# A change to a kernel

A Trainium2 kernel in raw Bass. Each change is traced through the code before it is run; then its result is given, and at the end why.

## The inputs

From the reference program:

~~~python
kernel_name = 'mk_adj_preln_d2_adj_64_d6db37'
_drawn_inputs = setup_inputs
def setup_inputs(seed: int = 0):
    np.random.seed(seed)
    _w = jnp.asarray
    def _rec_inputs():
        import jax
        import jax.numpy as jnp
        _gk = jax.random.key(seed)
        x = -0.0005207 + 1.001 * jax.random.normal(jax.random.fold_in(_gk, 1), (16, 1024, 64), jnp.float32)
        _w = (1.0 + jnp.arange(1024, dtype=jnp.float32)) ** -0.5
        _w = _w / _w.mean()
        _pij = jnp.clip(0.00390625 * _w[:, None] * _w[None, :], 0.0, 1.0)
        _a = jax.random.uniform(jax.random.fold_in(_gk, 2), (16, 1024, 1024)) < _pij
        _a = jnp.logical_or(_a, jnp.eye(1024, dtype=bool))
        _af = _a.astype(jnp.float32)
        _af = _af * jax.random.uniform(jax.random.fold_in(_gk, 3), (16, 1024, 1024), jnp.float32, 0.05, 1)
        adj = _af
        _nm = jnp.ones((16, 1024), dtype=bool)
        nodemask = _nm
        return x, adj, nodemask
    x, adj, nodemask = _rec_inputs()
    def _L0_gnn_setup():
        import jax, jax.numpy as jnp
        import numpy as np
        key = jax.random.key(seed)
        k1, k2 = jax.random.split(key)
        B, N, D = (8, 4096, 64)
        x = jax.random.normal(k1, (B, N, D), dtype=jnp.float32)
        A = jax.random.uniform(k2, (B, N, N), dtype=jnp.float32)
        return {'x': x, 'A': A}
    _L0_gnn_all = _L0_gnn_setup()
    _L0_gnn_in = {k: v for k, v in _L0_gnn_all.items() if k in ()}
    del _L0_gnn_all
    def _L1_gnn_setup():
        import jax, jax.numpy as jnp
        import numpy as np
        B, N, C, H = (8, 512, 64, 128)
        T, K = (10, 2)
        TAUS = (0.25, 0.5, 0.75)
        WTS = (0.25, 0.5, 0.25)
        EPS_GIN = 0.0
        AVG_DEG = 32.0
        key = jax.random.key(seed)
        ks = jax.random.split(key, 6)
        x = jax.random.normal(ks[0], (B, N, C), jnp.float32)
        u = jax.random.uniform(ks[1], (B, N, N))
        a = u < AVG_DEG / N
        adj = jnp.maximum(a, jnp.swapaxes(a, 1, 2)).astype(jnp.float32)
        mask = jax.random.bernoulli(ks[2], 0.9, (B, N))
        W1 = jax.random.normal(ks[3], (C, H), jnp.float32) / np.float32(np.sqrt(C))
        b1 = jnp.zeros((H,), jnp.float32)
        W2 = jax.random.normal(ks[4], (H, C), jnp.float32) / np.float32(np.sqrt(H))
        b2 = jnp.zeros((C,), jnp.float32)
        return {'x': x, 'adj': adj, 'mask': mask, 'W1': W1, 'b1': b1, 'W2': W2, 'b2': b2}
    _L1_gnn_all = _L1_gnn_setup()
    _L1_gnn_in = {k: v for k, v in _L1_gnn_all.items() if k in ('W1', 'b1', 'W2', 'b2', )}
    del _L1_gnn_all
    return {
        "x": x,
        "adj": adj,
        "nodemask": nodemask,
        "L1_gnn_W1": _L1_gnn_in["W1"],
        "L1_gnn_b1": _L1_gnn_in["b1"],
        "L1_gnn_W2": _L1_gnn_in["W2"],
        "L1_gnn_b2": _L1_gnn_in["b2"],
    }
def setup_inputs(seed=0):
    import zlib
    import numpy as np
    out = dict(_drawn_inputs(seed))
    spreads = {'L1_gnn_b1': (0.0, 0.1), 'L1_gnn_b2': (0.0, 0.1)}
    factors = {}
    for name, (base, spread) in spreads.items():
        noise = np.random.default_rng([zlib.crc32(name.encode()), seed]).standard_normal(out[name].shape)
        drawn = base * np.exp(spread * noise) if base else spread * noise
        out[name] = jnp.asarray(drawn.astype(out[name].dtype))
    for name, factor in factors.items():
        out[name] = (out[name] * factor).astype(out[name].dtype)
    return out
~~~

## The kernel

This version passes the check below. Parts that the changes do not touch are left out, as marked.

~~~python
from contextlib import ExitStack
import concourse.bass as bass
from concourse import mybir
ALU = mybir.AluOpType
ACT = mybir.ActivationFunctionType
F32 = mybir.dt.float32
F16 = mybir.dt.float16
I32 = mybir.dt.int32
AX = mybir.AxisListType.X
B, N, C, H = 16, 1024, 64, 128
P = 128
T = N // P
NP = B // 2
# ... lines 14 to 33 stand in the diff
class Token:
    def __init__(self, lane):
        self.lane, self.used, self.value = lane, False, None
class DmaToken:
    def __init__(self, sem, value):
        self.sem, self.value, self.used = sem, value, True
class Lane:
    def __init__(self, sem):
        self.sem, self.ops = sem, []
    def do(self, fn, *waits):
        t = Token(self)
        for w in waits:
            if w is not None:
                w.used = True
        self.ops.append((fn, [w for w in waits if w is not None], t))
        return t
    def count(self):
        n = 0
        for _, _, t in self.ops:
# ... lines 53 to 55 left out
    def issue(self, eng):
        seen = {}
        for fn, waits, t in self.ops:
            for w in waits:
                sem = w.sem if isinstance(w, DmaToken) else w.lane.sem
                if seen.get(id(sem), 0) < w.value:
# ... lines 62 to 81 left out
def program(nc, x_d, adj_d, mask_d, w1_d, b1_d, w2_d, b2_d, cf_d, ch_d, out_d):
    with ExitStack() as ctx:
        def sb(name, shape, dt=F32):
            return ctx.enter_context(nc.sbuf_tensor(name, shape, dt))
        def sem(name):
            return ctx.enter_context(nc.semaphore(name))
        banks = {k: ctx.enter_context(nc.psum_tensor("ps" + k, [P, 512], F32))
                 for k in ("T0", "T1", "L", "S0", "S1", "G0", "G1", "M")}
        X = sb("X", [P, 2, 2, T, C])
        H0A = sb("H0A", [P, 2 * T, C + 1])
        XC = sb("XC", [P, 2 * T, C])
        H1 = sb("H1", [P, T, 2, C])
        HL = sb("HL", [P, 2, 2, T, C], F16)
        NADJ = 4
        ADJ = sb("ADJ", [P, NADJ, N])
        ADJT = sb("ADJT", [P, 2, 4, P])
        OHB = sb("OHB", [P, 16384], F16)
# ... lines 99 to 115 stand in the diff
        W1 = sb("W1", [P, H])
        W2 = sb("W2", [P, C])
        B1 = sb("B1", [P, 1])
        B2 = sb("B2", [1, C])
        MU8 = sb("MU8", [P, P], mybir.dt.uint8)
        MKF = SL[:, 0, 0:128]
        MK = sb("MK", [P, B * T])
# ... lines 123 to 128 stand in the diff
        s_adj = [sem(f"s_adj{i}") for i in range(NADJ)]
        s_x = [sem(f"s_x{i}") for i in range(2)]
        s_out = [sem(f"s_out{i}") for i in range(2)]
        s_c = sem("s_c")
        f_p, f_d, f_l = sem("f_p"), sem("f_d"), sem("f_l")
        idf = CF[:, CF_ID:CF_ID + P]
        def dma(dst, src, sm, value, *waits):
            SP.do(lambda e: Done(e.dma_start(dst, src).then_inc(sm, 16)), *waits)
# ... lines 137 to 141 left out
        def const(dst, src):
            nonlocal n_c
            n_c += 16
            return dma(dst, src, s_c, n_c)
        const(CF[:, :], cf_d)
        const(CH[:, :, :], ch_d)
        const(W1[0:C, :], w1_d)
        const(W1[C:P, :], w1_d)
        const(W2[:, :], w2_d)
        const(B1[:, :], b1_d.rearrange("(h o) -> h o", o=1))
# ... lines 152 to 158 stand in the diff
        free = {k: None for k in banks}
        free["M"] = t_mk
        adj_n, adj_free = 0, [None] * NADJ
        at_free = [None, None]
        st = {"T": 0, "S": 0, "G": 0, "AT": 0}
        def ring(kind):
            k = f"{kind}{st[kind] % 2}"
            st[kind] += 1
# ... lines 167 to 173 stand in the diff
            sums, mean, var, sd, rs = (ST[:, i, :] for i in range(5))
            bc = lambda v: v.unsqueeze(2).to_broadcast([P, 2 * T, C])
            sq = H0A[:, :, 0:C] if tag == 0 else H1[:, :, :, :].rearrange("p t b c -> p (t b) c")
            a = DV.do(lambda e: e.tensor_reduce(sums, src, AX, ALU.add), *waits)
            a = DV.do(lambda e: e.tensor_scalar(mean, sums, 1.0 / C, None, ALU.mult), a)
            a = DV.do(lambda e: e.tensor_tensor(XC[:, :, :], src, bc(mean), ALU.subtract), a)
            a = DV.do(lambda e: e.tensor_tensor(sq, XC[:, :, :], XC[:, :, :], ALU.mult), a)
            a = DV.do(lambda e: e.tensor_reduce(var, sq, AX, ALU.add), a)
            a = AC.do(lambda e: e.activation(sd, var, ACT.Sqrt, bias=CF[:, CF_EPS:CF_EPS + 1],
                                             scale=1.0 / C), a, c_all)
            a = DV.do(lambda e: e.reciprocal(rs, sd), a)
            for i, o in enumerate(outs):
                r = ST[:, 4, T * i:T * i + T].unsqueeze(2).to_broadcast([P, T, C])
                xc = XC[:, T * i:T * i + T, :]
                last = DV.do(lambda e, o=o, r=r, xc=xc: e.scalar_tensor_tensor(
                    out=o, in0=xc, scalar=0.0, in1=r, op0=ALU.max, op1=ALU.mult), a)
            return last
        def load_x(g):
            sl = g % 2
            t = None
            for i in range(2):
                t = dma(X[:, sl, i], x_d[2 * g + i].rearrange("(t p) c -> p t c", p=P), s_x[sl],
                        32 * (g // 2) + 16 * (i + 1), x_free[sl])
            x_ready[g] = t
# ... lines 198 to 205 stand in the diff
            yield
            for b in range(2):
                t_cum = []
                t_nei = []
                for t in range(T):
                    bt = 2 * g + b
                    k = adj_n % NADJ
                    adj_n += 1
                    got = dma(ADJ[:, k, :], adj_d[bt, t * P:t * P + P, :], s_adj[k],
                              16 * ((adj_n - 1) // NADJ + 1), *(adj_free[k] or ()))
# ... lines 216 to 225 stand in the diff
                        tok.get("oh_read") if b == 0 else tok.get("nei_read"))
                    t_cum.append(d3)
                    for hf in range(2):
                        bk = ring("T")
                        for j in range(4):
                            c0 = (4 * hf + j) * P
                            tp = PE.do(lambda e, bk=bk, j=j, a=a, c0=c0: e.transpose(
                                banks[bk][:, j * P:j * P + P], a[:, c0:c0 + P], idf),
                                got, c_all, free[bk] if j == 0 else None)
                        i2 = st["AT"] % 2
                        st["AT"] += 1
                        ev = AC.do(lambda e, bk=bk, i2=i2: e.activation(
                            ADJT[:, i2], banks[bk][:, :].rearrange("p (k n) -> p k n", n=P), ACT.Copy),
                            tp, at_free[i2])
                        free[bk] = ev
                        for j in range(4):
                            kt = 4 * hf + j
                            mm = PE.do(lambda e, i2=i2, j=j, kt=kt, b=b, t=t: e.matmul(
                                banks["L"][:, 65 * (t % 4):65 * (t % 4) + 65], ADJT[:, i2, j, :],
# ... lines 245 to 298 left out
                nd = POS[:, b]
                for k in range(T):
                    for ch in range(2):
                        bk = ring("S")
                        def score(e, bk=bk, k=k, ch=ch):
                            o = banks[bk]
                            for j in range(4):
# ... lines 306 to 312 left out
                                if t == k:
                                    e.matmul(oj, CH[:, CH_ID, :], CH[:, CH_ID, :], start=False,
                                             stop=False, skip_group_check=True)
                            return e.matmul(o[:, :], CH[:, CH_NEG, :],
                                            CUM[:, k * N + 512 * ch:k * N + 512 * ch + 512],
                                            start=False, stop=True, skip_group_check=True)
                        w = PE.do(score, t_rem, t_nei[-1], free[bk])
                        ndc = nd[:, k, 512 * ch:512 * ch + 512]
                        free[bk] = AC.do(lambda e, ndc=ndc, bk=bk: e.activation(ndc, banks[bk][:, :],
                                                                              ACT.Relu), w,
                                         tok.get("pos_read"))
                    if k % 4 == 3:
                        yield
                tok["nei_read"] = w
                t_nd = free[bk]
                for ch in range(2):
                    bk = ring("S")
                    cs = slice(512 * ch, 512 * ch + 512)
                    def total(e, bk=bk, cs=cs, nd=nd):
                        for k in range(T):
                            m = e.matmul(banks[bk][:, :], CH[:, CH_ONE, :], nd[:, k, cs],
# ... lines 334 to 348 stand in the diff
                            bias=CF[:, CF_BIASQ + q:CF_BIASQ + q + 1]), w, tok.get("rq_read"))
                    free[bk] = r
                    for q in range(3):
# ... lines 352 to 363 stand in the diff
                        bk = ring("S")
                        cs = slice(512 * ch, 512 * ch + 512)
                        def place(e, bk=bk, k=k, cs=cs, nd=nd):
                            for j in range(k + 1):
                                m = e.matmul(banks[bk][:, :], CH[:, CH_PRE if j == k else CH_ONE, :],
                                             nd[:, j, cs], start=(j == 0), stop=(j == k))
                            return m
                        w = PE.do(place, t_nd, free[bk])
                        free[bk] = AC.do(lambda e, k=k, cs=cs, bk=bk, nd=nd: e.activation(
                            nd[:, k, cs], banks[bk][:, :], ACT.Copy), w)
# ... lines 374 to 383 stand in the diff
            yield
            for i in range(2):
                h1, hi, lo = H1[:, :, i, :], HL[:, 0, i], HL[:, 1, i]
                w = AC.do(lambda e, h1=h1, hi=hi: e.activation(hi, h1, ACT.Copy, scale=HSCALE), t_h1,
                          tok.get("oh_read"))
# ... lines 389 to 411 stand in the diff
            io = SL[:, 6:8, :].rearrange("p a n -> p (a n)")[:, 0:N]
            u = SL[:, 8:10, :].rearrange("p a n -> p (a n)")[:, 0:N]
            u2 = SL[:, 10:12, :].rearrange("p a n -> p (a n)")[:, 0:N]
            def on_pe(e):
                flag = e.value_load(any_ap)
                with e.If(flag):
                    with e.Fori(0, N // 2) as i:
                        f = e.value_load(fl_ap[:, bass.ds(i, 1)])
                        with e.If(f):
                            for _ in range(2):
                                e.wait_ge(f_d, 1)
                                e.sem_clear(f_d)
                                for k in range(T):
                                    gb = (g0, g1)[k // 4]
                                    for b in range(2):
                                        mm = e.matmul(gb[C * b:C * b + C, (k % 4) * P:(k % 4) * P + P],
                                                      COL[:, b, k, :].to_broadcast([P, C]),
                                                      CH[:, CH_ID, :], start=(k % 4 == 0),
                                                      stop=(k % 4 == 3), skip_group_check=True)
                                mm.then_inc(f_p, 1)
                return e.nop()
            def on_dve(e):
                def link(ins):
                    ins.then_inc(f_l, 1)
                    e.wait_ge(f_l, 1)
# ... lines 437 to 442 stand in the diff
                        f = e.value_load(fl_ap[:, bass.ds(i, 1)])
                        with e.If(f):
                            for odd in range(2):
                                for b in range(2):
                                    link(e.tensor_copy(COL[:, b], POS[:, b, :, bass.ds(i * 2 + odd, 1)]))
                                e.sem_inc(f_d, 1)
                                e.wait_ge(f_p, 1)
                                e.sem_clear(f_p)
# ... lines 451 to 456 stand in the diff
                                    c3 = cur.rearrange("q (n o) -> q n o", o=1)
                                    n3 = nxt.rearrange("q (n o) -> q n o", o=1)
                                    a0, a1, ar = stage_views(c3, p, k)
                                    b0, b1, br = stage_views(n3, p, k)
                                    link(e.tensor_tensor(b0, a0, a1, ALU.min))
                                    link(e.tensor_tensor(b1, a0, a1, ALU.max))
                                    if ar is not None:
# ... lines 464 to 473 stand in the diff
                                    link(e.tensor_tensor(u, u, u2, ALU.min))
                                    link(e.tensor_scalar(u, u, 1.0, 0.0, ALU.add, ALU.max))
                                    link(e.scalar_tensor_tensor(out=wt, in0=u, scalar=WTS[q], in1=wt,
                                                                op0=ALU.mult, op1=ALU.add))
                                link(e.tensor_tensor(nxt, cur, wt, ALU.mult))
# ... lines 479 to 494 stand in the diff
            pass
        def gather(ci, lane0, w, d0, nd, my):
            n0 = CLASSES[ci][0] + lane0
            c = Chunk()
            c.cols = w * nd
# ... lines 500 to 506 stand in the diff
                    .rearrange("p (k c) -> p k c", k=T)
                ps = POS[:, b, :, n0:n0 + w]
                waits = (tok["pos", b], oh_free[r], tok["nei_read"])
                if ci == 0:
                    for k4 in range(2):
                        ov = oh[:, 4 * k4:4 * k4 + 4, :].rearrange("p k (d n) -> p k d n", n=w)
                        pv = ps[:, 4 * k4:4 * k4 + 4, :].unsqueeze(2).to_broadcast([P, 4, nd, w])
                        iv = CH[:, CH_IOTA, d0:d0 + nd].unsqueeze(1).unsqueeze(3)\
                            .to_broadcast([P, 4, nd, w])
                        for kk in range(4):
                            t = DV.do(lambda e, ov=ov, pv=pv, iv=iv, kk=kk: e.tensor_tensor(
                                ov[:, kk], pv[:, kk], iv[:, kk], ALU.is_equal), *waits, c_all)
                else:
                    for j in range(nd):
                        t = DV.do(lambda e, oh=oh, ps=ps, j=j, d=d0 + j, w=w: e.tensor_scalar(
                            oh[:, :, j * w:j * w + w], ps, float(N + 1 + d), None, ALU.is_equal), *waits)
                ohs.append(oh)
            def mms(e):
                for k in range(T):
                    for part in range(2):
                        for b in range(2):
                            m = e.matmul(banks[bk][C * b:C * b + C, 0:c.cols], HL[:, part, b, k, :],
                                         ohs[b][:, k, :], start=(k == 0 and part == 0),
                                         stop=(k == T - 1 and part == 1), skip_group_check=True)
                return m
            c.mm = PE.do(mms, t, tok["hl"], free[bk])
            oh_free[r] = c.mm
# ... lines 534 to 598 stand in the diff
            w = n1 - n0
# ... lines 600 to 606 stand in the diff
                free[bk] = t
# ... lines 608 to 629 stand in the diff
                layer = t
            my["sorted", 3] = (loc, layer)
            my["spare"] = [a for a, _ in spare]
        def weigh_last(my):
# ... lines 634 to 651 stand in the diff
                        t = DV.do(lambda e, zc=zc, n=n, lane0=lane0: e.tensor_tensor(
                            zc, banks["M"][:, n - 256 - lane0:n - lane0], H1T[:, n:n + 256], ALU.add), s_)
                    free["M"] = t
                    yield
            my["z1"] = t
        def finish(g, my):
# ... lines 658 to 664 stand in the diff
            tok["red_read"] = t
            any_ap = ANY[0:1, g:g + 1].bitcast(I32)
            def patch(e):
                def link(ins):
                    ins.then_inc(f_l, 1)
                    e.wait_ge(f_l, 1)
                    e.sem_clear(f_l)
                flag = e.value_load(any_ap)
# ... lines 673 to 687 stand in the diff
            for b in range(2):
                bm = "M"
                for ch in range(2):
                    bk = ring("S")
                    w = PE.do(lambda e, b=b, ch=ch, bk=bk: e.matmul(
                        banks[bk][:, :], W1[C * b:C * b + C, :], z[ch][C * b:C * b + C, :], start=True,
                        stop=True), t_z, free[bk])
                    a = AC.do(lambda e, bk=bk, ch=ch: e.activation(hid[ch], banks[bk][:, :], ACT.Relu,
                                                                  bias=B1[:, 0:1]), w, hr[ch], t_z)
                    free[bk] = a
                    def second(e, ch=ch, bm=bm):
                        for j in range(4):
                            o = banks[bm][:, (4 * ch + j) * C:(4 * ch + j) * C + C]
                            e.matmul(o, hid[ch][:, j * P:j * P + P], W2[:, :], start=(ch == 0 and j == 0),
                                     stop=False, skip_group_check=True)
                            m = e.matmul(o, CF[0:1, CF_ONE:CF_ONE + P], B2[0:1, :], start=False,
                                         stop=(ch == 1 and j == 3), skip_group_check=True)
                        return m
                    y = PE.do(second, a, free[bm])
                    hr[ch] = y
                mk = MK[:, (2 * g + b) * T:(2 * g + b) * T + T].unsqueeze(2).to_broadcast([P, T, C])
                tv = tmp.rearrange("p (t c) -> p t c", c=C)
                t = DV.do(lambda e, tv=tv, mk=mk, bm=bm: e.tensor_tensor(
                    tv, banks[bm][:, :].rearrange("p (t c) -> p t c", c=C), mk, ALU.mult), y,
                    tok.get("tmp_read"), t_z)
                free[bm] = t
                xv = X[:, sl, b]
                t = PO.do(lambda e, tv=tv, xv=xv: e.tensor_tensor(xv, xv, tv, ALU.add), t)
                tok["tmp_read"] = t
                out_n[sl] += 16
# ... lines 718 to 772 stand in the diff
        @block.tensor
        def _(e):
            PE.issue(e)
        @block.scalar
        def _(e):
            AC.issue(e)
        @block.vector
        def _(e):
            DV.issue(e)
        @block.gpsimd
        def _(e):
            PO.issue(e)
        @block.sync
        def _(e):
# ... lines 787 to 789 left out
def constants():
# ... lines 791 to 798 left out
    for i, (_, _, slots) in enumerate(CLASSES):
        cf[:, CF_CAP + i] = -slots
    cf[:, CF_ONE:CF_ONE + P] = 1.0
    ch = np.zeros((P, 7, P), np.float16)
# ... lines 803 to 810 left out
def kernel(x, adj, nodemask, L1_gnn_W1, L1_gnn_b1, L1_gnn_W2, L1_gnn_b2):
# ... lines 812 to 815 left out
    cf, ch = constants()
# ... lines 817 to 820 left out
    arrays, args = {}, []
    for name, a in given.items():
        a = np.ascontiguousarray(a)
        arrays[f"in_{name}"] = a
        args.append(nc.dram_tensor(f"in_{name}", a.shape, mybir.dt.from_np(a.dtype),
# ... lines 826 to 830 left out
~~~

## The check

Each version is built for the chip and then run in the instruction-level simulator with its race detector on. The run must end, and the outputs must be finite and agree with the reference within bounds. A version can fail by a data race, a semaphore race, a deadlock, NaN or inf, wrong values, a read of memory that it has not written, or a refusal by the build. The simulator fills memory that was never written with NaN and refuses most reads of bytes that still belong to an earlier tile.

## Change 1, to the kernel above

~~~diff
--- before.py
+++ after.py
@@ -14,20 +14,19 @@
 TAUS = (0.25, 0.5, 0.75)
 WTS = (0.25, 0.5, 0.25)
 HSCALE = 4096.0
-PAD = 65536.0
 BIG = 1.0e9
 NOMATCH = 9999.0
-CLASSES = [(0, 8, 128), (8, 80, 32), (80, 256, 16), (256, 1024, 12)]
-NET12 = [
-    [(0, 8), (1, 7), (2, 6), (3, 11), (4, 10), (5, 9)],
-    [(0, 1), (2, 5), (3, 4), (6, 9), (7, 8), (10, 11)],
-    [(0, 2), (1, 6), (5, 10), (9, 11)],
-    [(0, 3), (1, 2), (4, 6), (5, 7), (8, 11), (9, 10)],
-    [(1, 4), (3, 5), (6, 8), (7, 10)],
-    [(1, 3), (2, 5), (6, 9), (8, 10)],
-    [(2, 3), (4, 5), (6, 7), (8, 9)],
-    [(4, 6), (5, 7)],
-    [(3, 4), (5, 6), (7, 8)],
+PREP = 33
+CLASSES = [(0, 8, 128), (8, 80, 32), (80, 256, 16), (256, 1024, 11)]
+NET11 = [
+    [(0, 9), (1, 6), (2, 4), (3, 7), (5, 8)],
+    [(0, 1), (3, 5), (4, 10), (6, 9), (7, 8)],
+    [(1, 3), (2, 5), (4, 7), (8, 10)],
+    [(0, 4), (1, 2), (3, 7), (5, 9), (6, 8)],
+    [(0, 1), (2, 6), (4, 5), (7, 8), (9, 10)],
+    [(2, 4), (3, 6), (5, 7), (8, 9)],
+    [(1, 2), (3, 4), (5, 6), (7, 8)],
+    [(2, 3), (4, 5), (6, 7)],
 ]
 CF_ID, CF_BIASQ, CF_WQ, CF_EPS, CF_CAP, CF_ONE, CF_N = 0, 128, 131, 134, 135, 139, 267
 (CH_ID, CH_NEG, CH_PRE, CH_ONE, CH_OFF, CH_IOTA, CH_SEL) = range(7)
@@ -99,17 +98,18 @@
         NEI = OHB[:, 0:8192]
         CUM = OHB[:, 8192:16384]
         POS = sb("POS", [P, 2, T, N], F16)
-        NSL = 16
+        NSL = 15
         SL = sb("SL", [P, NSL, 768])
         SA = sb("SA", [P, 16 * 176])
         SB = sb("SB", [P, 16 * 176])
         RED = sb("RED", [P, 256])
-        NVN = sb("NVN", [P, N])
-        COEF = sb("COEF", [P, 2, N], F16)
+        SZ = sb("SZ", [P, 1024])
+        COEF = sb("COEF", [P, 2, 2, N], F16)
         RQ = sb("RQ", [P, 3, 512], F16)
         H1T = sb("H1T", [P, N])
         ZF = sb("ZF", [P, N])
-        FL = sb("FL", [1, 2, N], F16)
+        FL = sb("FL", [1, N], F16)
+        FLO = sb("FLO", [1, 512], F16)
         ANY = sb("ANY", [1, NP])
         CF = sb("CF", [P, CF_N])
         CH = sb("CH", [P, 7, P], F16)
@@ -123,6 +123,7 @@
         ST = sb("ST", [P, 6, 2 * T])
         SK = sb("SK", [P, 8, T])
         FB = sb("FB", [P, 4])
+        MARK = sb("MARK", [P, 1])
         COL = sb("COL", [P, 2, T, 1], F16)
         s = {k: sem("s_" + k) for k in ("pe", "act", "dve", "pool", "sp")}
         PE, AC, DV, PO, SP = (Lane(s[k]) for k in ("pe", "act", "dve", "pool", "sp"))
@@ -152,7 +153,6 @@
         const(B2[:, :], b2_d.rearrange("(o c) -> o c", o=1))
         c_all = const(MU8[:, :], mask_d.rearrange("b (t p) -> (b t) p", p=P))
         t_one = DV.do(lambda e: e.memset(H0A[:, :, C:C + 1], 1.0))
-        t_zf = DV.do(lambda e: e.memset(ZF[:, :], 0.0))
         t = DV.do(lambda e: e.tensor_copy(MKF, MU8[:, :]), c_all)
         t = PE.do(lambda e: e.transpose(banks["M"][:, 0:P], MKF, idf), t, c_all)
         t_mk = DV.do(lambda e: e.tensor_copy(MK[:, :], banks["M"][:, 0:P]), t)
@@ -167,7 +167,6 @@
             return k
         tok = {}
         oh_free = [None, None]
-        pending = {}
         x_ready, x_free = {}, {0: None, 1: None}
         out_n = [0, 0]
         def layernorm_relu(src, outs, waits, tag):
@@ -198,8 +197,6 @@
         def prepare(g):
             nonlocal adj_n
             sl = g % 2
-            if g == 0:
-                load_x(0)
             xs = X[:, sl].rearrange("p b t c -> p (b t) c")
             t_h0 = layernorm_relu(xs, [H0A[:, T * i:T * i + T, 0:C] for i in range(2)],
                                   [x_ready[g], t_one, tok.get("h0_read"), tok.get("xc_read")], 0)
@@ -216,10 +213,11 @@
                     a = ADJ[:, k, :]
                     nei = NEI[:, t * N:t * N + N]
                     nd0 = nei[:, t * P:t * P + P]
-                    d = DV.do(lambda e, nei=nei, a=a: e.tensor_scalar(nei, a, 0.0, None, ALU.is_gt),
-                              got, tok.get("oh_read") if b == 0 else tok.get("nei_read"))
-                    d2 = DV.do(lambda e, nd0=nd0: e.tensor_tensor(nd0, nd0, CH[:, CH_OFF, :], ALU.mult),
-                               d, c_all)
+                    d = AC.do(lambda e, nei=nei, a=a: e.activation(nei, a, ACT.Sign), got,
+                              tok.get("oh_read") if b == 0 else tok.get("nei_read"))
+                    d2 = AC.do(lambda e, nei=nei: e.activation(nei, nei, ACT.Relu), d)
+                    d2 = PO.do(lambda e, nd0=nd0: e.tensor_tensor(nd0, nd0, CH[:, CH_OFF, :], ALU.mult),
+                               d2, c_all)
                     t_nei.append(d2)
                     d3 = DV.do(lambda e, t=t, nei=nei: e.tensor_tensor_scan(
                         CUM[:, t * N:t * N + N], nei, nei, 0.0, ALU.add, ALU.max), d2,
@@ -334,15 +332,17 @@
                                          start=(k == 0), stop=(k == T - 1))
                         return m
                     w = PE.do(total, t_nd, free[bk])
-                    hs = slice(C * b, C * b + C)
-                    AC.do(lambda e, bk=bk, cs=cs, hs=hs: e.activation(
-                        NVN[hs, cs], banks[bk][hs, :], ACT.Copy, scale=-PAD), w, tok.get("nvn_read"))
+                    fl = FL[0:1, cs] if b == 0 else FLO[0:1, :]
                     for i, (n0, n1, d) in enumerate(CLASSES):
-                        lo, hi = max(n0, 512 * ch), min(n1, 512 * ch + 512)
+                        lo, hi = max(n0 - 512 * ch, 0), min(n1 - 512 * ch, 512)
                         if lo < hi:
-                            AC.do(lambda e, bk=bk, lo=lo, hi=hi, i=i, ch=ch, b=b: e.activation(
-                                FL[0:1, b, lo:hi], banks[bk][0:1, lo - 512 * ch:hi - 512 * ch], ACT.Relu,
-                                bias=CF[0:1, CF_CAP + i:CF_CAP + i + 1]), w, tok.get("fl_read"))
+                            f = AC.do(lambda e, bk=bk, lo=lo, hi=hi, i=i, fl=fl: e.activation(
+                                fl[:, lo:hi], banks[bk][0:1, lo:hi], ACT.Relu,
+                                bias=CF[0:1, CF_CAP + i:CF_CAP + i + 1]), w, *tok.get("fl_read", ()))
+                    if b == 1:
+                        f = PO.do(lambda e, cs=cs: e.tensor_tensor(FL[0:1, cs], FL[0:1, cs], FLO[0:1, :],
+                                                                   ALU.add), f)
+                        tok["fl_read"] = (f,)
                     for q in range(3):
                         r = AC.do(lambda e, bk=bk, q=q: e.activation(
                             RQ[:, q, :], banks[bk][:, :], ACT.Abs, scale=TAUS[q],
@@ -352,12 +352,12 @@
                         r = AC.do(lambda e, q=q: e.activation(
                             RQ[:, q, :], RQ[:, q, :], ACT.Relu, scale=-WTS[q],
                             bias=CF[:, CF_WQ + q:CF_WQ + q + 1]), free[bk])
-                    co = COEF[:, b, cs]
+                    co = COEF[:, sl, b, cs]
                     r = PO.do(lambda e, co=co: e.tensor_tensor(co, RQ[:, 0, :], RQ[:, 1, :], ALU.add), r,
-                              tok.get("coef_read"))
+                              tok.get(("coef_read", sl)))
                     r = PO.do(lambda e, co=co: e.tensor_tensor(co, co, RQ[:, 2, :], ALU.add), r)
                     tok["rq_read"] = r
-                    tok["coef", b] = r
+                    tok["coef", sl, b] = r
                 yield
                 for k in reversed(range(T)):
                     for ch in range(2):
@@ -374,10 +374,7 @@
                     if k % 4 == 0:
                         yield
                 tok["pos", b] = free[bk]
-            w = PO.do(lambda e: e.tensor_tensor(FL[:, 0, :], FL[:, 0, :], FL[:, 1, :], ALU.add),
-                      tok["pos", 1])
-            tok["any"] = DV.do(lambda e, g=g: e.tensor_reduce(ANY[0:1, g:g + 1], FL[:, 0, :], AX, ALU.add),
-                               w)
+            tok["any"] = DV.do(lambda e, g=g: e.tensor_reduce(ANY[0:1, g:g + 1], FL[:, :], AX, ALU.add), f)
             xs = X[:, sl].rearrange("p b t c -> p (b t) c")
             t_h1 = layernorm_relu(xs, [H1[:, :, i, :] for i in range(2)], [t_x1, tok.get("h1_read")], 1)
             tok["xc_read"] = t_h1
@@ -389,23 +386,23 @@
                 w = DV.do(lambda e, h1=h1, hi=hi, lo=lo: e.scalar_tensor_tensor(
                     out=lo, in0=h1, scalar=HSCALE, in1=hi, op0=ALU.mult, op1=ALU.subtract), w)
             tok["hl"] = w
+            tok["h1"] = t_h1
+            yield
+        def turn(g):
             for hf in range(2):
                 bk = ring("T")
                 for j in range(4):
                     h1 = H1[:, 4 * hf + j].rearrange("p b c -> p (b c)")
                     tp = PE.do(lambda e, bk=bk, j=j, h1=h1: e.transpose(
-                        banks[bk][:, j * P:j * P + P], h1, idf), t_h1, free[bk] if j == 0 else None)
+                        banks[bk][:, j * P:j * P + P], h1, idf), tok["h1"], free[bk] if j == 0 else None)
                 free[bk] = AC.do(lambda e, bk=bk, hf=hf: e.activation(
                     H1T[:, 512 * hf:512 * hf + 512], banks[bk][:, :], ACT.Copy), tp, tok.get("h1t_read"))
             tok["h1_read"] = tp
             tok["h1t"] = free[bk]
-            if g + 1 < NP:
-                load_x(g + 1)
-            yield
         def overflow(g, my):
             g0, g1 = banks["G0"], banks["G1"]
             any_ap = ANY[0:1, g:g + 1].bitcast(I32)
-            fl_ap = FL[0:1, 0, :].bitcast(I32)
+            fl_ap = FL[0:1, :].bitcast(I32)
             va, vb = SL[:, 0:2, :].rearrange("p a n -> p (a n)")[:, 0:N], \
                 SL[:, 2:4, :].rearrange("p a n -> p (a n)")[:, 0:N]
             wt = SL[:, 4:6, :].rearrange("p a n -> p (a n)")[:, 0:N]
@@ -437,6 +434,7 @@
                     e.sem_clear(f_l)
                 flag = e.value_load(any_ap)
                 with e.If(flag):
+                    link(e.memset(ZF[:, :], -BIG))
                     link(e.memset(u, 1.0))
                     link(e.tensor_tensor_scan(io, u, u, 0.0, ALU.add, ALU.max))
                     with e.Fori(0, N // 2) as i:
@@ -451,6 +449,10 @@
                                 for j, gb in enumerate((g0, g1)):
                                     link(e.tensor_scalar(va[:, 512 * j:512 * j + 512], gb[:, :], 1024.5,
                                                          BIG, ALU.is_lt, ALU.mult))
+                                link(e.tensor_scalar(u, va, 0.5 * BIG, None, ALU.is_gt))
+                                link(e.tensor_reduce(FB[:, 3:4], u, AX, ALU.add))
+                                link(e.tensor_scalar(FB[:, 0:1], FB[:, 3:4], -1.0, float(N), ALU.mult,
+                                                     ALU.add))
                                 link(e.tensor_tensor(va, va, H1T[:, :], ALU.max))
                                 cur, nxt = va, vb
                                 for p, k in merge_stages(N):
@@ -464,10 +466,9 @@
                                         link(e.tensor_copy(br, ar))
                                     cur, nxt = nxt, cur
                                 nv = FB[:, 0:1]
-                                link(e.tensor_copy(nv, NVN[:, bass.ds(i * 2 + odd, 1)]))
                                 link(e.memset(wt, 0.0))
                                 for q in range(3):
-                                    link(e.tensor_scalar(FB[:, 1:2], nv, -TAUS[q] / PAD, 1.0 - TAUS[q],
+                                    link(e.tensor_scalar(FB[:, 1:2], nv, TAUS[q], 1.0 - TAUS[q],
                                                          ALU.mult, ALU.add))
                                     link(e.tensor_scalar(u, io, FB[:, 1:2], None, ALU.subtract))
                                     link(e.tensor_scalar(u2, u, -1.0, None, ALU.mult))
@@ -479,16 +480,16 @@
                                 link(e.tensor_reduce(FB[:, 2:3], nxt, AX, ALU.add))
                                 link(e.tensor_tensor(ZF[:, bass.ds(i * 2 + odd, 1)], FB[:, 2:3],
                                                      H1T[:, bass.ds(i * 2 + odd, 1)], ALU.add))
-                return e.nop()
-            my["any_pe"] = PE.do(on_pe, tok["any"], tok["pos", 0], tok["pos", 1], free["G0"], free["G1"],
+                return e.memset(MARK[:, :], 0.0)
+            PE.do(on_pe, tok["any"], tok["pos", 0], tok["pos", 1], free["G0"], free["G1"],
                                  c_all)
-            my["zf"] = DV.do(on_dve, tok["any"], tok["h1t"], t_zf, my["any_pe_wait"], tok.get("sl_read"),
-                             *tok.get("last_dve", ()))
+            my["zf"] = DV.do(on_dve, tok["any"], tok["h1t"], tok.get("mark"), *tok.get("sl_read", ()))
+            tok["mark"] = my["zf"]
         def chunks_of(ci):
             n0, n1, d = CLASSES[ci]
             w = n1 - n0
             if ci == 3:
-                return [(0, 512, j, 1) for j in range(d)] + [(512, 256, j, 2) for j in range(0, d, 2)]
+                return [(0, 512, j, 1) for j in range(d)] + [(512, 256, j, min(2, d - j)) for j in range(0, d, 2)]
             per = 512 // w
             return [(0, w, j, min(per, d - j)) for j in range(0, d, per)]
         class Chunk:
@@ -500,7 +501,6 @@
             r = st["OH"] = (st.get("OH", -1) + 1) % 2
             c.bk = ring("G")
             bk = c.bk
-            take_up(bk)
             ohs = []
             for b in range(2):
                 oh = OHB[:, (2 * r + b) * 4096:(2 * r + b) * 4096 + T * c.cols]\
@@ -534,65 +534,55 @@
             tok["oh_last"] = c.mm
             c.args = (ci, lane0, w, d0, nd)
             return c
-        def evacuate(c, slot, *waits):
-            ci, lane0, w, d0, nd = c.args
-            n0 = CLASSES[ci][0] + lane0
-            for j in range(nd):
-                t = DV.do(lambda e, j=j, w=w, n0=n0, d=d0 + j, bk=c.bk: e.scalar_tensor_tensor(
-                    out=slot(d)[:, lane0:lane0 + w], in0=NVN[:, n0:n0 + w], scalar=PAD * (d + 1),
-                    in1=banks[bk][:, j * w:j * w + w], op0=ALU.add, op1=ALU.max), c.mm, *waits)
-            free[c.bk] = t
-            return t
-        def take_up(bk):
-            if bk in pending:
-                pending.pop(bk)()
-        def gather_all(ci, slot, my, *waits):
+        def gather_all(ci, put, my, *waits):
             for a in chunks_of(ci):
                 c = gather(ci, *a, my)
-                def up(c=c):
-                    my["ev", ci] = evacuate(c, slot, *waits)
-                take_up("G1" if c.bk == "G0" else "G0")
-                pending[c.bk] = up
+                for dst, src in put(c.cols, *a):
+                    t = AC.do(lambda e, dst=dst, src=src, bk=c.bk: e.activation(
+                        dst, banks[bk][:, src], ACT.Copy), c.mm, *waits)
+                free[c.bk] = t
                 yield
-            take_up(c.bk)
+            my["ev", ci] = t
         def batcher(ci, my):
             n0, n1, d = CLASSES[ci]
             w = n1 - n0
-            cur, nxt = (v[:, 0:d * w].rearrange("p (d n) -> p d n", n=w) for v in (SA, SB))
+            cur, nxt = (v[:, 0:d * w].rearrange("p (d n) -> p d n", n=w) for v in (SZ if ci == 0 else SA, SB))
             t = my["ev", ci]
             for p, k in merge_stages(d):
                 a0, a1, ar = stage_views(cur, p, k)
                 b0, b1, br = stage_views(nxt, p, k)
                 wb = (t, tok.get("sb_read"))
-                t = DV.do(lambda e, b0=b0, a0=a0, a1=a1: e.tensor_tensor(b0, a0, a1, ALU.min), *wb)
-                t = DV.do(lambda e, b1=b1, a0=a0, a1=a1: e.tensor_tensor(b1, a0, a1, ALU.max), *wb)
+                t = DV.do(lambda e, b0=b0, a0=a0, a1=a1: e.tensor_tensor(b0, a0, a1, ALU.max), *wb)
+                t = DV.do(lambda e, b1=b1, a0=a0, a1=a1: e.tensor_tensor(b1, a0, a1, ALU.min), *wb)
                 if ar is not None:
                     t = DV.do(lambda e, br=br, ar=ar: e.tensor_copy(br, ar), *wb)
                 cur, nxt = nxt, cur
                 yield
+            tok["sb_read"] = t
             my["sorted", ci] = (cur, t)
-        def coef_rows(ci, lane0, w, d0, nd):
+        def coef_rows(my, ci, lane0, w, d0, nd):
             n0 = CLASSES[ci][0] + lane0
             bk = ring("G")
-            take_up(bk)
+            co = COEF[:, my["sl"]]
             def mms(e):
-                for b in range(2):
-                    o = banks[bk][C * b:C * b + C, 0:w * nd]
-                    if ci == 0:
-                        ov = o.rearrange("p (d n) -> p d n", n=w)
-                        for n in range(w):
-                            m = e.matmul(ov[:, :, n], COEF[:, b, n0 + n:n0 + n + 1].to_broadcast([P, C]),
+                oo = [banks[bk][C * b:C * b + C, 0:w * nd] for b in range(2)]
+                if ci == 0:
+                    ov = [o.rearrange("p (d n) -> p d n", n=w) for o in oo]
+                    for n in range(w):
+                        for b in range(2):
+                            m = e.matmul(ov[b][:, :, n], co[:, b, n0 + n:n0 + n + 1].to_broadcast([P, C]),
                                          CH[:, CH_SEL, d0:d0 + nd], start=(n == 0), stop=(n == w - 1),
                                          skip_group_check=True)
-                    else:
-                        for j in range(nd):
-                            m = e.matmul(o[:, j * w:j * w + w],
+                else:
+                    for j in range(nd):
+                        for b in range(2):
+                            m = e.matmul(oo[b][:, j * w:j * w + w],
                                          CH[:, CH_SEL, d0 + j:d0 + j + 1].to_broadcast([P, C]),
-                                         COEF[:, b, n0:n0 + w], start=(j == 0), stop=(j == nd - 1),
+                                         co[:, b, n0:n0 + w], start=(j == 0), stop=(j == nd - 1),
                                          skip_group_check=True)
                 return m
-            t = PE.do(mms, tok["coef", 0], tok["coef", 1], free[bk], c_all)
-            tok["coef_last"] = t
+            t = PE.do(mms, tok["coef", my["sl"], 0], tok["coef", my["sl"], 1], free[bk], c_all)
+            tok["coef_read", my["sl"]] = t
             return bk, t
         def weigh(ci, my):
             n0, n1, d = CLASSES[ci]
@@ -600,7 +590,7 @@
             cur, t = my["sorted", ci]
             flat = cur.rearrange("p d n -> p (d n)")
             for lane0, w_, d0, nd in chunks_of(ci):
-                bk, mm = coef_rows(ci, lane0, w_, d0, nd)
+                bk, mm = coef_rows(my, ci, lane0, w_, d0, nd)
                 v = flat[:, d0 * w:(d0 + nd) * w]
                 t = DV.do(lambda e, v=v, bk=bk, n=nd * w: e.tensor_tensor(v, v, banks[bk][:, 0:n], ALU.mult),
                           t, mm)
@@ -608,22 +598,23 @@
                 yield
             r = DV.do(lambda e: e.tensor_reduce(RED[:, n0:n1], cur.rearrange("p d n -> p n d"), AX, ALU.add),
                       t, tok.get("red_read"))
-            tok["sb_read"] = r
+            if ci == 1:
+                tok["sb_read"] = r
             my["red", ci] = r
             yield
         def network(my):
-            loc = list(range(12))
-            spare = [(i, None) for i in range(12, NSL)]
+            loc = list(range(11))
+            spare = [(i, None) for i in range(11, NSL)]
             layer = my["ev", 3]
-            for level in NET12:
+            for level in NET11:
                 t = None
                 for i, j in level:
                     (la, lb) = loc[i], loc[j]
                     (s1, r1), (s2, r2) = spare.pop(0), spare.pop(0)
                     DV.do(lambda e, la=la, lb=lb, s1=s1: e.tensor_tensor(SL[:, s1, :], SL[:, la, :],
-                                                                        SL[:, lb, :], ALU.min), layer, r1)
+                                                                        SL[:, lb, :], ALU.max), layer, r1)
                     t = DV.do(lambda e, la=la, lb=lb, s2=s2: e.tensor_tensor(SL[:, s2, :], SL[:, la, :],
-                                                                            SL[:, lb, :], ALU.max), layer, r2)
+                                                                            SL[:, lb, :], ALU.min), layer, r2)
                     loc[i], loc[j] = s1, s2
                     spare += [(la, t), (lb, t)]
                     yield
@@ -634,18 +625,18 @@
             loc, t = my["sorted", 3]
             done = {}
             for lane0, w, d0, nd in chunks_of(3):
-                bk, mm = coef_rows(3, lane0, w, d0, nd)
+                bk, mm = coef_rows(my, 3, lane0, w, d0, nd)
                 for j in range(nd):
                     v = SL[:, loc[d0 + j], lane0:lane0 + w]
                     t = DV.do(lambda e, v=v, bk=bk, j=j, w=w: e.tensor_tensor(
                         v, v, banks[bk][:, j * w:j * w + w], ALU.mult), my["sorted", 3][1], mm)
                     d = d0 + j
                     s_ = PE.do(lambda e, v=v, d=d, w=w: e.matmul(
-                        banks["M"][:, 0:w], idf, v, start=(d == 0), stop=(d == 11)), t,
+                        banks["M"][:, 0:w], idf, v, start=(d == 0), stop=(d == 10)), t,
                         free["M"] if d == 0 else None)
                 free[bk] = t
                 yield
-                if d0 + nd == 12:
+                if d0 + nd == 11:
                     z = my["z"]
                     for n in range(256 + lane0, 256 + lane0 + w, 256):
                         zc = z[n // 512][:, n % 512:n % 512 + 256]
@@ -658,7 +649,7 @@
             sl = g % 2
             sp = my["spare"]
             z = my["z"]
-            hid = [SL[:, sp[2], 0:512], SB[:, 0:512]]
+            hid = [SL[:, sp[2], 0:512], SZ[:, 0:512]]
             tmp = SL[:, sp[3], 0:512]
             t = DV.do(lambda e: e.tensor_tensor(z[0][:, 0:256], RED[:, :], H1T[:, 0:256], ALU.add),
                       my["red", 0], my["red", 1], my["red", 2], my["sorted", 3][1])
@@ -673,15 +664,12 @@
                 with e.If(flag):
                     for ch in range(2):
                         mask = tmp.bitcast(I32)
-                        for n0, n1, d in CLASSES:
-                            lo, hi = max(n0, 512 * ch), min(n1, 512 * ch + 512)
-                            if lo < hi:
-                                link(e.tensor_scalar(mask[:, lo - 512 * ch:hi - 512 * ch], NVN[:, lo:hi],
-                                                     -PAD * (d + 0.5), None, ALU.is_lt))
-                        link(e.copy_predicated(z[ch], mask, ZF[:, 512 * ch:512 * ch + 512]))
-                return e.nop()
-            t = DV.do(patch, t, my["z1"])
-            tok["h1t_read"] = tok["nvn_read"] = tok["fl_read"] = t
+                        zf = ZF[:, 512 * ch:512 * ch + 512]
+                        link(e.tensor_scalar(mask, zf, -0.5 * BIG, None, ALU.is_gt))
+                        link(e.copy_predicated(z[ch], mask, zf))
+                return e.memset(MARK[:, :], 0.0)
+            t = tok["mark"] = DV.do(patch, t, my["z1"], tok["mark"])
+            tok["h1t_read"] = t
             t_z = t
             yield
             hr = [None, None]
@@ -718,55 +706,62 @@
                 x_free[sl] = dma(out_d[2 * g + b].rearrange("(t p) c -> p t c", p=P), xv, s_out[sl],
                                  out_n[sl], t)
                 yield
-            tok["sl_read"] = t
-            my["done"] = t
-            tok["sb_free"] = y
-        def along(main, side):
-            main, side = list(main), side
-            for _ in main:
+            tok["sl_read"] = (t, y)
+        def together(*gens):
+            total = max(n for n, _ in gens)
+            done = [0] * len(gens)
+            for i in range(total):
+                for j, (n, gen) in enumerate(gens):
+                    while done[j] * total < (i + 1) * n:
+                        next(gen, None)
+                        done[j] += 1
+            for _, gen in gens:
+                for _ in gen:
+                    pass
+        def chain(*gens):
+            for gen in gens:
+                yield from gen
+        load_x(0)
+        load_x(1)
+        together((1, prepare(0)))
+        turn(0)
+        for g in range(NP):
+            my = {"sl": g % 2}
+            overflow(g, my)
+            def put(buf):
+                def places(cols, lane0, w, d0, nd):
+                    yield buf[:, d0 * w:d0 * w + cols], slice(0, cols)
+                return places
+            def put_last(cols, lane0, w, d0, nd):
+                for j in range(nd):
+                    yield SL[:, d0 + j, lane0:lane0 + w], slice(j * w, j * w + w)
+            later = tok.get("sl_read", ())
+            c3 = gather_all(3, put_last, my, my["zf"], *later)
+            for _ in chain(gather_all(0, put(SZ), my, *later),
+                           gather_all(1, put(SA), my, tok.get("sa_read"))):
                 pass
-        def run(gen, *others):
-            for _ in gen:
+            together((17, c3), (52, chain(batcher(0, my), batcher(1, my), weigh(0, my), weigh(1, my))))
+            for _ in gather_all(2, put(SA), my, my["sorted", 1][1]):
                 pass
-        for _ in prepare(0):
-            pass
-        for g in range(NP):
-            my = {"any_pe_wait": None}
-            overflow(g, my)
-            slot_a = {}
-            for ci in range(3):
-                n0, n1, d = CLASSES[ci]
-                v = SA[:, 0:d * (n1 - n0)].rearrange("p (d n) -> p d n", n=n1 - n0)
-                slot_a[ci] = lambda d_, v=v: v[:, d_, :]
-            c3 = gather_all(3, lambda d_: SL[:, d_, :], my, my["zf"], tok.get("sl_read"))
-            def some(gen, n):
-                for _ in range(n):
-                    next(gen, None)
-            run(gather_all(0, slot_a[0], my, my["zf"], tok.get("sb_read")))
-            some(c3, 4)
-            run(batcher(0, my))
-            run(weigh(0, my))
-            run(gather_all(1, slot_a[1], my, tok.get("sb_read")))
-            some(c3, 4)
-            run(batcher(1, my))
-            run(weigh(1, my))
-            run(c3)
-            run(gather_all(2, slot_a[2], my, my["red", 0], my["sorted", 1][1]))
+            tok["fl_read"] = (my["zf"], tok["oh_last"])
             tok["oh_read"] = tok["oh_last"]
             tok["pos_read"] = tok["oh_last"]
-            nxt = prepare(g + 1) if g + 1 < NP else iter(())
-            keep = dict(tok)
             def tail():
                 yield from batcher(2, my)
                 yield from weigh(2, my)
+                tok["sa_read"] = my["red", 2]
                 yield from network(my)
                 sp = my["spare"]
                 my["z"] = [SL[:, sp[0], 0:512], SL[:, sp[1], 0:512]]
                 yield from weigh_last(my)
                 yield from finish(g, my)
-            run(tail())
-            tok["coef_read"] = tok["coef_last"]
-            run(nxt)
+            if g + 1 < NP:
+                together((76, tail()), (PREP, prepare(g + 1)))
+                turn(g + 1)
+                if g + 2 < NP:
+                    load_x(g + 2)
+            else:
+                together((1, tail()))
         for lane in (PE, AC, DV, PO, SP):
             lane.count()
         block = ctx.enter_context(nc.Block())
~~~

### Trace

1. Hunks in order.
- Constants: `PAD` goes, class 3 drops to 11 slots, `NET12` becomes `NET11`, `PREP` appears.
- Buffers: `NSL` 16 to 15; `NVN` out, `SZ` in; `COEF` doubled; `FL` halved, `FLO` and `MARK` added.
- The start-up `ZF` memset and `pending` go; `load_x` moves out of `prepare`.
- `NEI` is made by ACT (Sign, Relu) and Pool (diagonal) instead of DVE.
- Flags go through `FL`/`FLO`; `COEF` is indexed by `sl`; `ANY` is reduced after `f`.
- H1 transposes move to `turn`.
- `overflow` counts neighbours itself, fills `ZF` with `-BIG`, and ends in a `MARK` memset.
- Evacuation of G0/G1 becomes ACT copies into `SZ`, `SA`, `SL`; sorting becomes descending.
- `coef_rows` interleaves b; `hid[1]` is `SZ`; `patch` masks by `ZF`.
- The driver interleaves c3 with the small sorts, and `tail` with `prepare(g + 1)`.

2. Space, bytes per partition. X 8192, H0A 4160, XC 4096, H1 4096, HL 4096, ADJ 16384, ADJT 4096, OHB 32768, POS 32768: 110656. SL 46080, SA and SB 22528, RED 1024, SZ 4096, COEF 8192, RQ 3072, H1T and ZF 8192: 203840. FL 2048, FLO 1024, ANY 32, CF 1068, CH 1792, W1 512, W2 256, B1 4, B2 256, MU8 128, MK 512: 211472. ST 384, SK 256, FB 16, MARK 4, COL 32: 212164. The Trainium skill's SBUF page leaves about 208 KiB, about 212,800. The margin is about 650 bytes, enough for small alignment padding; the net growth is 4 bytes.

3. Is descending order right? h1 is at least 0, and an unmatched slot gathers 0, so padding sorts to the end or ties with a true zero. The tent coefficients sit at τ(n-1) from the low end. TAUS (0.25, 0.5, 0.75) with WTS (0.25, 0.5, 0.25) are symmetric, so counting from the high end gives the same sum. The largest position is at most n-1, hence padding gets weight 0. Values agree.

4. `NET11` has 5+5+4+5+5+4+4+3 = 35 comparators in 8 layers, no index twice in a layer; it coincides with the known 35-comparator network for 11 inputs. Slots: spares 11 to 14. Layer one's comparator (0,9) writes 11 and 12 and frees 0 and 9; the second writes 13 and 14; the third reuses 0 and 9 after token `t`. Four spares remain for z, hid[0], tmp. The last 256-wide chunk has nd = min(2, 11-10) = 1, so `d0 + nd == 11` and `stop=(d == 10)` meet their ends.

5. Does the NEI move lose an order that the DVE queue gave? For b=0 the ACT write waits `oh_read`, the last gather matmul. For b=1 it waits `nei_read`, the last score matmul. That matmul reads `CUM`, which the DVE scan wrote, behind `t_rem`; `t_rem`'s definition is left out, but score also read CUM before the change under that same wait. The scan therefore precedes it and the ACT write. Forward: Sign, Relu waits `d`, Pool waits `d2, c_all`, scan waits the Pool token. Each partition's bytes stay with one Pool core. The line that frees ADJ is left out; `d` is still the instruction that reads ADJ.

6. Flags. ch=0 gives class ranges 0:8, 8:80, 80:256, 256:512; ch=1 gives only 0:512. All of FL is written. FLO at b=1, ch=1 waits `(f,)`, the Pool add that read it. In the next pair `fl_read` is `(my["zf"], tok["oh_last"])`: DVE loads end before zf, and PE loads precede `oh_last`. `tok["any"]` waits the last Pool add.

7. Overflow. `va` is BIG where the position value is below 1024.5; `FB[:,3:4]` counts those and `FB[:,0:1]` becomes N minus it, each under `link`. The quantile line now uses `TAUS[q]` without PAD: consistent. `ZF` is filled with -BIG under the same flag that guards its read in `patch`, so no unwritten read. Both nodes of a flagged pair are computed for both batches, so replacing all of them is right.

8. Can PE gathers overwrite G0 while DVE still reads it in `on_dve`? `free["G0"]` is not set by overflow. The first gather matmul, though, waits `t`, a DVE one-hot placed after `on_dve`, which ends in links and the MARK memset. DVE is strict FIFO. Closed. MARK itself: `patch` waits `tok["mark"]`, and so does the next `on_dve`.

9. SA, SB, SZ. Batcher(0): 28 stages, result in SZ; batcher(1): 15, result in SB; batcher(2): 10, result in SA. `sb_read` is set after each batcher, and by weigh(1), the only reduction that reads SB. SA for class 2 waits `my["sorted", 1][1]`, the last reader of SA; SA for class 1 in the next pair waits red 2. SZ as `hid[1]` is written after `t_z`, behind red 0; the next pair's copies wait `(t, y)`, and y is the last matmul reading it. SL: zf waits both t (Pool reads tmp) and y; c3 waits zf.

10. Interleaving. Every token waited on is emitted earlier, so emission order is a valid order for the token waits and no cycle arises among them. `finish` and `prepare` share S0/S1, each updating `free[bk]` before yielding. Of tail and prepare, M is used by tail only in the printed lines; prepare's omitted part is not visible. `COEF` of pair g is slot g%2, while prepare(g+1) writes the other, waiting `coef_read` of that slot.

11. H1T is rewritten by `turn(g + 1)`, after `patch` via `h1t_read`. H1 waits for the transposes of `turn(g)` through `h1_read`. X slot g%2 is reloaded by `load_x(g + 2)` after the output DMAs, whose cumulative count covers both b. The initial two loads use separate semaphores.

12. `coef_rows`: b=0 writes partitions 0-63 and b=1 64-127. The skill's PSUM page gives zero regions per bank and quadrant, so the two start flags do not disturb each other. ACT copies from PSUM to fp32 SBUF are legal, and Pool touches only SBUF in the new adds and multiply.

13. No printed line yields a failure. The riskiest new access is the ACT copy into `SZ` of the next pair while the second-layer matmuls may still read it; `tok["sl_read"] = (t, y)` closes it. The remainder of the risk lies in omitted parts of `prepare`, now interleaved with `tail`. The forecast is a pass.

Verdict before the run: it passes the check (chance of passing: 80 in 100).

### Result

The version passed the check.

## Why change 1 passed

A near version failed with a data race:

~~~text
RaceCondition: Single-core race (core 0)
READ(X) without proper synchronization with prior op WRITE(X) that updates s_x0 to 48, but this READ only waited on s_x0 >= 32. The prior op is SDMA packets on HWDGE queue of SP (qSPDynamicHW) engines 0,1,2,3,4,5,6,7,8,9,10,11,12,13,14,15 (#44 on engine 0).
Prior Instruction I-38129 :  SP DMACopy out=[dt.float32@X_set:[[2048, 128], [64, 8], [1, 64]]] in=[dt.float32@in_x_set+262144:[[64, 128], [8192, 8], [1, 64]]] queue=qSPDynamicHW mode=Copy oob_is_err=True cce_op=AluOpType.bypass single_packet=False ant_dge_precooked=True  update:S[s_x0]+=16
[cut]
~~~

From that version to this one:

~~~diff
--- before.py
+++ after.py
@@ -198,6 +198,4 @@
             nonlocal adj_n
             sl = g % 2
-            if g == 0:
-                load_x(0)
             xs = X[:, sl].rearrange("p b t c -> p (b t) c")
             t_h0 = layernorm_relu(xs, [H0A[:, T * i:T * i + T, 0:C] for i in range(2)],
@@ -389,6 +387,4 @@
                     out=lo, in0=h1, scalar=HSCALE, in1=hi, op0=ALU.mult, op1=ALU.subtract), w)
             tok["hl"] = w
-            if g + 1 < NP:
-                load_x(g + 1)
             tok["h1"] = t_h1
             yield
@@ -726,4 +722,6 @@
             for gen in gens:
                 yield from gen
+        load_x(0)
+        load_x(1)
         together((1, prepare(0)))
         turn(0)
@@ -761,4 +759,6 @@
                 together((76, tail()), (PREP, prepare(g + 1)))
                 turn(g + 1)
+                if g + 2 < NP:
+                    load_x(g + 2)
             else:
                 together((1, tail()))
~~~

The easiest break is refilling `X[:, sl]` for pair g+2 while `finish(g)` still adds into it (`xv = X[:, sl, b]`, then `e.tensor_tensor(xv, xv, tv, ALU.add)`). `load_x` takes `x_free[sl]` when it is called, so the call must follow the `finish` that sets it. Here `load_x(g + 2)` stands after `together((76, tail()), (PREP, prepare(g + 1)))`. It therefore waits for the second output DMA's cumulative count, and each output DMA waits for its Pool add.

The near version called `load_x(g + 1)` inside `prepare(g)`. With `prepare(1)` interleaved with `tail()` of pair 0, `load_x(2)` is recorded early. If `prepare` has 33 yields, as `PREP` says, its last segment runs after 74 of the tail's 76, before either batch's residual add is recorded, so `x_free[0]` is still `None`.

The message fits: the input offset 262144 is batch 4, the first of pair 2, and it raises `s_x0` to 48, while the reader waited only for 32, pair 0's data. The reader is likely `finish(0)`'s Pool add; the message does not name it.

The kernel before the change had the same call but ran `run(tail())` before `run(nxt)`. The deciding rule is in the code: a wait captures the token that exists when the call is made.

The trace in hindsight. The forecast was right. Step 11 decided it: `load_x(g + 2)` "after the output DMAs, whose cumulative count covers both b". It did not quote `x_free[sl]` or work through the emission order. Step 13 instead ranked the `SZ` copy as riskiest; that order is also sound, through `(t, y)`.

Step 5 names only `d` as the reader of `ADJ`; the PE transposes of `a` read it too, as they did before the change. The 212164 bytes, the growth of 4 and the 35 comparators recount correctly. The 28, 15 and 10 stages are the counts of a Batcher merge sort for 128, 32 and 16 slots; `merge_stages` itself is left out.

Step 4's "known 35-comparator network" rests on recall. Steps 5 and 10 lean on left-out lines: the definition of `t_rem`, the freeing of `ADJ`, and any use of bank M inside `prepare`. The pass settles those doubts, and the allocation, for the check only; a run on the chip is not run.

To carry over. When a generator that issues a prefetch is interleaved with the generator that still uses the same buffer slot, check which release token exists at the moment the prefetch call is made, not only that the call names a token.
